# Hybrid network of attention, LoRA-expert, Mamba and quantised linear stages

A Trainium2 kernel in raw Bass, and a series of changes to it. Each change is traced through the code, then its result is given.

The kernel keeps the activations X in SBUF and runs eight stages in sequence: attention, expert layers, a Mamba layer and quantised linear layers. In the stages ATTN_A and ATTN_M every engine walks the same list STEPS: TensorE projects, scores and multiplies by V, ScalarE copies and exponentiates, VectorE reduces and normalises, GPSIMD finishes the bf16 splits and scales the outputs, and SP moves data by DMA. Buffers of different stages and steps share column ranges of one SBUF arena, and the eight PSUM banks are passed round by index. Semaphore counts order the engines; running counters such as xn_ready, tr_done and xt_ready carry the layer norm and transposes of the next stage into the tail of the current one.

## The inputs

The reference program's inputs, by name, type and shape:

~~~text
L0_attn_a_x: float32 [2, 512, 512]
L0_attn_a_wq: float32 [512, 512]
L0_attn_a_wk: float32 [512, 128]
L0_attn_a_wv: float32 [512, 128]
L0_attn_a_wo: float32 [512, 512]
L0_attn_b_W_in: float32 [2048, 512]
L0_attn_b_conv_w: float32 [1024, 4]
L0_attn_b_conv_b: float32 [1024]
L0_attn_b_W_x: float32 [64, 1024]
L0_attn_b_W_dt: float32 [1024, 32]
L0_attn_b_b_dt: float32 [1024]
L0_attn_b_A_log: float32 [1024, 16]
L0_attn_b_D: float32 [1024]
L0_attn_b_W_out: float32 [512, 1024]
L0_ffn_W_base: float32 [512, 512]
L0_ffn_b_base: float32 [512]
L0_ffn_W_gate: float32 [8, 512]
L0_ffn_A: float32 [8, 16, 512]
L0_ffn_B: float32 [8, 512, 16]
L1_attn_a_wq: float32 [512, 512]
L1_attn_a_wk: float32 [512, 16]
L1_attn_a_wv: float32 [512, 16]
L1_attn_a_wo: float32 [512, 512]
L1_attn_b_wq: float32 [512, 512]
L1_attn_b_bq: float32 [512]
L1_attn_b_wk: float32 [512, 512]
L1_attn_b_bk: float32 [512]
L1_attn_b_wv: float32 [512, 512]
L1_attn_b_bv: float32 [512]
L1_attn_b_wl: float32 [512, 512]
L1_attn_b_bl: float32 [512]
L1_ffn_qweight: int32 [64, 512]
L1_ffn_qzeros: int32 [4, 64]
L1_ffn_scales: float32 [4, 512]
L1_ffn_bias: float32 [512]
~~~

## The kernel

This version passes the check below. Parts that the changes do not touch are left out, as marked.

~~~python
import concourse.bass as bass
from concourse import mybir
from contextlib import ExitStack
F32 = mybir.dt.float32
BF16 = mybir.dt.bfloat16
I32 = mybir.dt.int32
ALU = mybir.AluOpType
ACT = mybir.ActivationFunctionType
AX = mybir.AxisListType
P = 128
BATCH, SEQ, DIM = 2, 512, 512
TOK = BATCH * SEQ
NT = TOK // P
NTB = NT // BATCH
KC = DIM // P
HEADS, HD = 32, 16
HPC = P // HD
D_IN, NSTATE, DT_RANK, CONV = 1024, 16, 32, 4
DTILES = D_IN // P
EXPERTS, LORA = 8, 16
ER = EXPERTS * LORA
FCAT = ER + EXPERTS
NEG = -1.0e30
SCALE = HD ** -0.5
LN_EPS, RMS_EPS = 1e-5, 1e-6
def hybrid_kernel(nc, x, a_wq, a_wk, a_wv, a_wo, m_win, m_convw, m_convb, m_wx, m_wdt, m_bdt, m_alog, m_d, m_group,
# ... lines 27 to 29 left out
    with ctx:
        def sb(name, shape, dt=F32):
            return ctx.enter_context(nc.sbuf_tensor(name, shape, dt))
        def sem(name):
            return ctx.enter_context(nc.semaphore(name))
        X = sb("X", [P, NT, DIM])
        XT = sb("XT", [P, KC, TOK])
# ... lines 37 to 51 left out
        ARENA = 37888
        arena = sb("arena", [P, ARENA])
        def at(off, n, dt=F32):
            v = arena[:, off:off + n]
            return v if dt == F32 else v.bitcast(dt)
        XN = at(9216, 4096).rearrange("p (t c) -> p t c", t=NT)
        PS = ctx.enter_context(nc.psum_tensor("PS", [P, 8, 512], F32))
# ... lines 59 to 72 left out
        ORDER = {s: [0, 2, 4, 6, 1, 3, 5, 7] if s == QUANT_1 else list(range(NT)) for s in range(8)}
        TR_BANK = {s: {FFN_1: 4, ATTN_H: 4, QUANT_1: 0}.get(s, 6) for s in range(8)}
        LINEAR = {FFN_0: 0, FFN_1: 1, QUANT_0: 2, QUANT_1: 3}
        class Own:
            def __init__(self, eng, s):
                self.eng, self.s, self.n = eng, s, 0
            def done(self, ins):
                self.n += 1
                ins.then_inc(self.s, 1)
                self.eng.wait_ge(self.s, self.n)
        def ln_stats(dve, own, s, p):
            t = ORDER[s][p]
            if s == 0:
                dve.wait_ge(x_loaded[t // NTB], 16)
            own.done(nc.vector.bn_stats(bn[:, t, :], X[:, t, :]))
            nc.vector.bn_aggr(mv[:, t, :], bn[:, t, :]).then_inc(ln_stat, 1)
        def ln_rstds(pool, own, s, positions=range(NT)):
            for p in positions:
                t = ORDER[s][p]
                pool.wait_ge(ln_stat, NT * s + p + 1)
                own.done(nc.gpsimd.tensor_scalar(rstd[:, t, :], mv[:, t, 1:2], LN_EPS, None, ALU.add))
                nc.gpsimd.tensor_tensor(rstd[:, t, :], rstd[:, t, :], minus_half[:, 0:1], ALU.pow).then_inc(ln_rstd, 1)
        def ln_apply(dve, s, p):
            t = ORDER[s][p]
            dve.wait_ge(ln_rstd, NT * s + p + 1)
            nc.vector.tensor_scalar(XN[:, t, :], X[:, t, :], mv[:, t, 0:1], rstd[:, t, :],
                                    ALU.subtract, ALU.mult).then_inc(xn_ready, 1)
        def layer_norm(dve, own, s):
            for t in range(NT):
                ln_stats(dve, own, s, t)
                if t >= 1:
                    ln_apply(dve, s, t - 1)
            ln_apply(dve, s, NT - 1)
        def transposes(pe, s, positions):
            for p in positions:
                t = ORDER[s][p]
                pe.wait_ge(xn_ready, NT * s + p + 1)
                if p >= 2:
                    pe.wait_ge(xt_ready, NT * s + p - 1)
                for k in range(KC):
                    last = nc.tensor.transpose(PS[:, TR_BANK[s] + p % 2, k * P:k * P + P], XN[:, t, k * P:k * P + P], ident[:, :])
                last.then_inc(tr_done, 1)
        def xt_copies(act, s, positions):
            for p in positions:
                t = ORDER[s][p]
                act.wait_ge(tr_done, NT * s + p + 1)
                nc.scalar.copy(XT[:, :, t * P:t * P + P],
                               PS[:, TR_BANK[s] + p % 2, :].rearrange("p (k n) -> p k n", k=KC)).then_inc(xt_ready, 1)
        def add_bias(pool, s, bias, loaded, n):
            pool.wait_ge(loaded, n)
            for p, t in enumerate(ORDER[s]):
                pool.wait_ge(xn_ready, NT * s + p + 1)
                nc.gpsimd.tensor_tensor(X[:, t, :], X[:, t, :], bias[:, :], ALU.add).then_inc(x_bias, 1)
        LAG = 2
        def transposes_behind(pe, nxt, p):
            if nxt is not None and p >= LAG:
                transposes(pe, nxt, (p - LAG,))
        KV = {ATTN_A: 8, ATTN_M: 1}
        DMA = 16
# ... lines 132 to 137 left out
                         o_in=[sem(f"o_in{s}{i}") for i in range(2)])
        split_q = {s: nc.dram_tensor(f"split_q{s}", [3, DIM, TOK], BF16, kind="Internal").ap() for s in KV}
        split_k = {s: nc.dram_tensor(f"split_k{s}", [3, KV[s] * HD, TOK], BF16, kind="Internal").ap() for s in KV}
        a_wo_sb = at(0, 2048).rearrange("p (k n) -> p k n", k=KC)
        a_wq_sb = at(2048, 2048).rearrange("p (k n) -> p k n", k=KC)
        a_wk_sb = at(4096, 512).rearrange("p (k n) -> p k n", k=KC)
        a_wv_sb = at(4608, 512).rearrange("p (k n) -> p k n", k=KC)
        o_raw = at(35840, 2048).rearrange("p (r n) -> p r n", r=4)
        den = at(2048, 1024).rearrange("p (r n) -> p r n", r=2)
        mt = at(3072, 512).bitcast(BF16).rearrange("p (r n) -> p r n", r=2)
        nmf = sb("nmf", [P, 4, 16])
        nmr = sb("nmr", [P, 4, 16])
        nm3 = sb("nm3", [P, 4, 3, 16], BF16)
        Q6 = at(5120, 16384).bitcast(BF16).rearrange("p (h n) -> p h n", h=HEADS)
        K6 = at(21504, 4096).bitcast(BF16).rearrange("p (g n) -> p g n", g=8)
        V = at(25600, 2048).rearrange("p (t g d) -> p t g d", t=NT, g=8)
        PT = at(27648, 4096).rearrange("p (r h n) -> p r h n", r=2, h=4)
        spl = at(27648, 1536).bitcast(BF16).rearrange("p (r k n) -> p r k n", r=2, k=3)
        rest = at(29184, 1024).rearrange("p (r n) -> p r n", r=2)
        OT = at(31744, 4096).rearrange("p (m n) -> p m n", m=KC)
        GH = 16
        GROUPS = BATCH * HEADS // GH
        FILLS = [(qt, h, n) for h4 in range(0, GH, 4) for qt, n in ((0, 4), (1, 2), (2, 1), (3, 1))
                 for h in range(h4, h4 + 4, n)]
        PROJ = [("k", 0, 0), ("k", 0, 1)] + [("q", m, b) for b in range(BATCH) for m in range(KC)]
        BACK = {ATTN_A: [6 + 6 * KC, 6 * KC], ATTN_M: [6 + 6 * KC, 6 * KC]}
        def attention_steps():
            steps = [("proj", i) for i in range(2 + KC)] + [("v", 0)]
            late = [("proj", 2 + KC + i) for i in range(KC)]
            for f in range(len(FILLS)):
                if f % 11 == 0:
                    steps.append(late.pop(0))
                steps.append(("fill", 0, f))
            steps.append(("nmt", 0))
            outs0 = [("out", t) for t in range(NTB)]
            per = GH // 4 * 8
            for g in range(GROUPS):
                f = 0
                for u in range(per):
                    steps.append(("st", g * per + u))
                    if u % 2 and g * per + u >= 3:
                        steps.append(("pv", (g * per + u - 3) // 2))
                        if (g * per + u - 3) // 2 % 8 == 1 and (g * per + u - 3) // 16 >= 1:
                            steps.append(("norm", (g * per + u - 3) // 16 - 1))
                    while g + 1 < GROUPS and f < len(FILLS) and f < 2.2 * (u + 1):
                        steps.append(("fill", g + 1, f))
                        f += 1
                    if g + 1 < GROUPS and u == 22:
                        steps.append(("nmt", g + 1))
                    if g == 2 and u % 4 == 0 and u >= 8 and outs0:
                        steps.append(outs0.pop(0))
            last = GROUPS * per // 2 - 1
            steps += [("pv", last)] + [("early", NTB + t) for t in range(NTB)] + [("next", 0), ("norm", last // 8)]
            steps += [("out", NTB + t) for t in range(NTB)]
            return steps
        STEPS = attention_steps()
        RING = [x for x in STEPS if x[0] in ("fill", "nmt", "out")]
        ABANKS = (0, 1, 6)
        NA = len(ABANKS)
        OB = 7
        def out_bank(t):
            return 2 + t - NTB if t >= NTB else ABANKS[ring_of(("out", t)) % NA]
        def ring_of(step):
            return RING.index(step)
        def attention_sp(sp, s):
            m, kv = am[s], KV[s]
            def send_back(i):
                kind, mm, b = PROJ[i]
                sp.wait_ge(m["spl_out"][i % 2], DMA * (i // 2 + 1))
                if kind == "k" and b == 0:
                    return
# ... lines 209 to 219 left out
            for step in STEPS:
                if step[0] == "proj":
# ... lines 222 to 226 left out
                    sp.dma_start(dst[:, :, b * SEQ:b * SEQ + SEQ].rearrange("k p n -> p k n"),
                                 spl[0:rows, i % 2, :, :]).then_inc(m["spl_out"][i % 2], DMA)
                    if i >= 1 and i != 2 + KC:
                        send_back(i - 1)
                    if i in (1 + KC, 1 + 2 * KC):
                        send_back(i)
                elif step[0] == "pv" and step[1] % 4 == 3:
# ... lines 234 to 237 left out
                    if c >= 2:
                        sp.wait_ge(m["norm"], c - 1)
                    for j in range(4):
                        r = hq % 2 * 64 + HD * j
# ... lines 242 to 245 left out
        def attention_pe(pe, s, nxt):
# ... lines 247 to 249 left out
            for step in STEPS:
                if step[0] == "proj":
                    i = step[1]
                    kind, mm, b = PROJ[i]
                    if i < LAG:
                        transposes(pe, s, (NT - LAG + i,))
                    pe.wait_ge(xt_ready, NT * s + (NTB if i == 0 else NT))
                    w = a_wk_sb[:, :, 0:kv * HD] if kind == "k" else a_wq_sb[:, :, mm * P:mm * P + P]
                    if i >= 4:
                        pe.wait_ge(m["rest"], i - 3)
                    for k in range(KC):
                        last = nc.tensor.matmul(PS[0:w.shape[2], 2 + i % 4, :], w[:, k, :], XT[:, k, b * SEQ:b * SEQ + SEQ],
                                                start=k == 0, stop=k == KC - 1)
                    last.then_inc(m["prj_ps"], 1)
                elif step[0] == "v":
                    for t in range(NT):
                        for k in range(KC):
                            last = nc.tensor.matmul(PS[:, 6 + t // 4, t % 4 * kv * HD:(t % 4 + 1) * kv * HD],
                                                    XT[:, k, t * P:t * P + P], a_wv_sb[:, k, 0:kv * HD],
                                                    start=k == 0, stop=k == KC - 1)
                        if t % 4 == 3:
                            last.then_inc(m["v_ps"], 1)
                elif step[0] == "fill":
# ... lines 273 to 283 left out
                    for e in range(n):
# ... lines 285 to 289 left out
                        last = nc.tensor.matmul(o[:, qt * P:w], identb[:, :], mask_qk[:, :], start=False, stop=True)
                    last.then_inc(m["fill"], 1)
                elif step[0] == "nmt":
                    g = step[1]
# ... lines 294 to 297 left out
                    for qt in range(4):
                        last = nc.tensor.transpose(o[0:48, qt * P:qt * P + P],
                                                   nm3[:, qt, :, :].rearrange("p k h -> p (k h)"), identb[:, :])
                    last.then_inc(m["fill"], 1)
                elif step[0] == "st":
                    u = step[1]
                    i, kt, pair = u // 8, u // 2 % 4, u % 2
                    b, hq = i // 8, i % 8
                    g = i // (GH // 4)
                    if u % (GH * 2) == 0:
                        pe.wait_ge(m["mt_in"][g % 2], DMA * 3 * (g // 2 + 1))
                    if u >= 2:
                        pe.wait_ge(m["exp"], u - 1)
                    k0, w = b * SEQ + kt * P, SEQ - kt * P
                    for e in range(2):
                        hh = 4 * hq + 2 * pair + e
                        o = PS[:, 2 + u % 2 * 2 + e, 0:w]
                        nc.tensor.matmul(o, K6[0:99, hh // group, k0:k0 + P], Q6[0:99, hh, k0:(b + 1) * SEQ],
                                         start=True, stop=False)
                        last = nc.tensor.matmul(o[:, 0:P], identb[:, :], mask_kq[:, :], start=False, stop=True)
                    last.then_inc(m["st"], 1)
                elif step[0] == "pv":
                    v = step[1]
# ... lines 321 to 329 left out
                    for j in range(4):
                        hh = 4 * hq + j
                        last = nc.tensor.matmul(PS[32 * j:32 * j + 32, OB, kt * P:SEQ],
                                                V[:, b * NTB + kt, hh // group, :], PT[:, v % 2, j, 0:w],
                                                start=kt == 0, stop=kt == 3, tile_position=(0, 32 * j))
                    last.then_inc(m["pv"], 1)
                elif step[0] == "out":
                    t = step[1]
                    if t < NTB:
                        pe.wait_ge(m["ring"], ring_of(step) - NA + 1)
                    pe.wait_ge(m["norm"], KC * (t // NTB + 1))
                    for k in range(0 if t < NTB else KC - 1, KC):
                        last = nc.tensor.matmul(PS[:, out_bank(t), :], OT[:, k, t * P:t * P + P], a_wo_sb[:, k, :],
                                                start=k == 0, stop=k == KC - 1)
                    last.then_inc(m["fill"], 1)
                    if t >= NTB:
                        transposes_behind(pe, nxt, t)
                elif step[0] == "early":
                    t = step[1]
                    pe.wait_ge(m["exp"], GROUPS * GH * 2)
                    pe.wait_ge(m["norm"], 2 * KC - 1)
                    for k in range(KC - 1):
                        nc.tensor.matmul(PS[:, out_bank(t), :], OT[:, k, t * P:t * P + P], a_wo_sb[:, k, :],
                                         start=k == 0, stop=False)
                elif step[0] == "next" and nxt is not None:
                    pe.wait_ge(m["ring"], len(RING) - NTB)
                    pe.wait_ge(m["o_sb"], HEADS // 4 * BATCH)
                    transposes(pe, nxt, range(LAG))
        def attention_act(act, s, nxt):
            m, kv = am[s], KV[s]
            for step in STEPS:
                if step[0] == "proj":
                    i = step[1]
                    if i < LAG:
                        xt_copies(act, s, (NT - LAG + i,))
                    rows = kv * HD if PROJ[i][0] == "k" else P
                    act.wait_ge(m["prj_ps"], i + 1)
                    if i >= 2:
                        act.wait_ge(m["spl_out"][i % 2], DMA * (i // 2))
                    nc.scalar.copy(spl[0:rows, i % 2, 0, :], PS[0:rows, 2 + i % 4, :]).then_inc(m["hi"], 1)
                elif step[0] == "next" and nxt is not None:
                    xt_copies(act, nxt, range(NT - LAG))
                elif step[0] == "v":
                    for n in range(2):
                        act.wait_ge(m["v_ps"], n + 1)
                        src = PS[:, 6 + n, 0:4 * kv * HD].rearrange("p (t g d) -> p t g d", t=4, g=kv)
                        for t in range(4):
                            last = nc.scalar.copy(V[:, 4 * n + t, 0:kv, 0:HD], src[:, t, :, :])
                        last.then_inc(m["v_sb"], 1)
                elif step[0] == "st":
                    u = step[1]
                    kt, pair, v = u // 2 % 4, u % 2, u // 2
                    w = SEQ - kt * P
                    act.wait_ge(m["st"], u + 1)
                    if u == 0:
                        act.wait_ge(m["spl_out"][0], DMA * (len(PROJ) // 2))
                        act.wait_ge(m["spl_out"][1], DMA * (len(PROJ) // 2))
                    if v >= 2:
                        act.wait_ge(m["pv"], v - 1)
                    nc.scalar.activation(PT[:, v % 2, 2 * pair:2 * pair + 2, 0:w], PS[:, 2 + u % 2 * 2:4 + u % 2 * 2, 0:w],
                                         ACT.Exp, scale=SCALE).then_inc(m["exp"], 1)
        def attention_dve(dve, own, s, nxt):
            m, kv = am[s], KV[s]
            for step in STEPS:
                if step[0] == "proj":
                    i = step[1]
                    rows = kv * HD if PROJ[i][0] == "k" else P
                    dve.wait_ge(m["hi"], i + 1)
                    if i >= 2:
                        dve.wait_ge(m["lo"], i - 1)
                    nc.vector.tensor_tensor(rest[0:rows, i % 2, :], PS[0:rows, 2 + i % 4, :], spl[0:rows, i % 2, 0, :],
                                            ALU.subtract).then_inc(m["rest"], 1)
                elif step[0] == "fill":
                    g, f = step[1:]
                    a = ring_of(step)
                    qt, h, n = FILLS[f]
                    dve.wait_ge(m["fill"], a + 1)
                    red = nc.vector.tensor_reduce(nmf[:, qt, h:h + n],
                                                  PS[:, ABANKS[a % NA], 0:n * (qt + 1) * P].rearrange("p (h n) -> p h n", h=n),
                                                  AX.X, ALU.max, negate=True)
                    red.then_inc(m["ring"], 1)
                    if f == len(FILLS) - 1:
                        dve.wait_ge(m["ring"], a + 1)
                        if g >= 1:
                            dve.wait_ge(m["fill"], ring_of(("nmt", g - 1)) + 1)
                        own.done(nc.vector.tensor_copy(nm3[:, :, 0, :], nmf[:, :, :]))
                        own.done(nc.vector.tensor_tensor(nmr[:, :, :], nmf[:, :, :], nm3[:, :, 0, :], ALU.subtract))
                        own.done(nc.vector.tensor_copy(nm3[:, :, 1, :], nmr[:, :, :]))
                        nc.vector.tensor_tensor(nm3[:, :, 2, :], nmr[:, :, :], nm3[:, :, 1, :],
                                                ALU.subtract).then_inc(m["nm3"], 1)
                        dve.wait_ge(m["nm3"], g + 1)
                elif step[0] == "nmt":
                    g = step[1]
                    a = ring_of(step)
                    dve.wait_ge(m["fill"], a + 1)
                    if g == 0:
                        dve.wait_ge(m["rest"], len(PROJ))
                        dve.wait_ge(m["prj_ps"], len(PROJ))
                    if g >= 2:
                        dve.wait_ge(m["mt_in"][g % 2], DMA * 3 * (g // 2))
                    nc.vector.tensor_copy(mt[0:48, g % 2, :],
                                          PS[:, ABANKS[a % NA], :].bitcast(BF16)[0:48, 0:SEQ]).then_inc(m["ring"], 1)
                elif step[0] == "pv" and step[1] % 4 == 3:
                    i = step[1] // 4
                    dve.wait_ge(m["pv"], step[1] + 1)
                    if i >= 4:
                        dve.wait_ge(m["norm"], i // 2 - 1)
                    nc.vector.tensor_copy(o_raw[:, i % 4, :], PS[:, OB, :]).then_inc(m["o_sb"], 1)
                elif step[0] == "norm":
                    c = step[1]
                    dve.wait_ge(m["o_in"][c % 2], DMA * 16 * (c // 2 + 1))
                    nc.vector.reciprocal(den[:, c % 2, :], den[:, c % 2, :]).then_inc(m["rden"], 1)
                elif step[0] == "out":
                    t = step[1]
                    a = ring_of(step)
                    dve.wait_ge(m["fill"], a + 1)
                    nc.vector.tensor_tensor(X[:, t, :], X[:, t, :], PS[:, out_bank(t), :], ALU.add).then_inc(m["ring"], 1)
                    dve.wait_ge(m["ring"], a + 1)
                    if nxt is not None:
                        ln_stats(dve, own, nxt, t)
                        if t > NTB:
# ... lines 451 to 457 left out
        def attention_pool(pool, own, s, nxt):
# ... lines 459 to 465 left out
            for step in STEPS:
                if step[0] == "proj":
                    i = step[1]
                    rows = kv * HD if PROJ[i][0] == "k" else P
                    pool.wait_ge(m["rest"], i + 1)
                    nc.gpsimd.tensor_copy(spl[0:rows, i % 2, 1, :], rest[0:rows, i % 2, :]).then_inc(m["mid"], 1)
                    pool.wait_ge(m["mid"], i + 1)
                    nc.gpsimd.tensor_tensor(spl[0:rows, i % 2, 2, :], rest[0:rows, i % 2, :], spl[0:rows, i % 2, 1, :],
                                            ALU.subtract).then_inc(m["lo"], 1)
                elif step[0] == "nmt":
                    g = step[1]
                    b, h0 = g * GH // HEADS, g * GH % HEADS
                    pool.wait_ge(m["ring"], ring_of(step) + 1)
                    for k in range(3):
                        pool.dma_start(Q6[96 + k:97 + k, h0:h0 + GH, b * SEQ:b * SEQ + SEQ],
                                     mt[GH * k:GH * k + GH, g % 2, :]).then_inc(m["mt_in"][g % 2], DMA)
                elif step[0] == "next" and nxt is not None:
                    ln_rstds(pool, own, nxt, range(NTB))
                elif step[0] == "norm":
                    c = step[1]
                    b, mm = c // KC, c % KC
                    pool.wait_ge(m["rden"], c + 1)
                    o = OT[:, mm, b * SEQ:b * SEQ + SEQ]
                    nc.gpsimd.tensor_tensor(o, o, den[:, c % 2, :], ALU.mult).then_inc(m["norm"], 1)
        ffn_names = ["h_ps", "h_sb", "hw", "hwt_ps", "hwt_sb", "logit", "exp"]
        fm = {s: {n: sem(f"{n}{s}") for n in ffn_names} for s in (FFN_0, FFN_1)}
        Hcat = at(27648, NT * FCAT).rearrange("p (t n) -> p t n", t=NT)
        HW = at(28736, NT * ER).rearrange("p (t n) -> p t n", t=NT)
        HWT = at(29760, NT * P).rearrange("p (t n) -> p t n", t=NT)
        rt = [at(30784 + 64 * i, 64).rearrange("p (t e) -> p t e", t=NT) for i in range(8)]
        r1 = [at(31296 + 8 * i, 8) for i in range(6)]
        def last_tiles(p, ahead=LAG):
            return (p + ahead,) if p in range(NT - LAG - ahead, NT - ahead) else ()
        def ffn_pe(pe, s, nxt):
# ... lines 500 to 510 left out
            def base(t):
                if t >= 3:
                    pe.wait_ge(x_done, NT * LINEAR[s] + t - 2)
                for k in range(KC):
                    nc.tensor.matmul(PS[:, 2 + t % 3, :], XT[:, k, t * P:t * P + P], Wf[:, k, :], start=k == 0, stop=False)
            base(0)
            base(1)
            for t in range(NT):
# ... lines 519 to 521 left out
                if t >= 2:
                    pe.wait_ge(m["hwt_sb"], t - 1)
                nc.tensor.transpose(PS[:, t % 2, 0:P], HW[:, t, :], ident[:, :]).then_inc(m["hwt_ps"], 1)
                if t + 2 < NT:
                    base(t + 2)
                pe.wait_ge(m["hwt_sb"], t + 1)
                nc.tensor.matmul(PS[:, 2 + t % 3, :], HWT[:, t, :], Wbt[:, :], start=False, stop=True).then_inc(out_ps, 1)
                transposes_behind(pe, nxt, t)
        def ffn_act(act, s, nxt):
            m = fm[s]
            for t in range(NT):
                xt_copies(act, s, last_tiles(t))
                act.wait_ge(m["h_ps"], t + 1)
                nc.scalar.copy(Hcat[:, t, :], PS[:, t % 2, 0:FCAT]).then_inc(m["h_sb"], 1)
            act.wait_ge(m["logit"], 1)
            nc.scalar.activation(rt[1], rt[0], ACT.Exp).then_inc(m["exp"], 1)
            for t in range(NT):
                act.wait_ge(m["hwt_ps"], t + 1)
                nc.scalar.copy(HWT[:, t, :], PS[:, t % 2, 0:P]).then_inc(m["hwt_sb"], 1)
                if nxt is not None and t >= LAG:
                    xt_copies(act, nxt, (t - LAG,))
        def ffn_dve(dve, own, s):
# ... lines 544 to 548 left out
            TT, TR, TS = nc.vector.tensor_tensor, nc.vector.tensor_reduce, nc.vector.tensor_scalar
# ... lines 550 to 579 left out
        def add_outputs(dve, own, s, banks, nxt):
            for p, t in enumerate(ORDER[s]):
                dve.wait_ge(out_ps, NT * LINEAR[s] + p + 1)
                dve.wait_ge(x_bias, NT * LINEAR[s] + p + 1)
                nc.vector.tensor_tensor(X[:, t, :], X[:, t, :], PS[:, banks[p % len(banks)], :], ALU.add).then_inc(x_done, 1)
                dve.wait_ge(x_done, NT * LINEAR[s] + p + 1)
                if nxt is not None:
                    ln_stats(dve, own, nxt, p)
                    if p >= 1:
                        ln_apply(dve, nxt, p - 1)
            if nxt is not None:
                ln_apply(dve, nxt, NT - 1)
# ... lines 592 to 597 left out
        def quant_loads(sp):
            src = g_qw.rearrange("(g q) n -> q g n", g=4)
            for q in range(16):
                sp.dma_start(qw_sb[8 * q:8 * q + 8, :, :], src[q, :, :].partition_broadcast(8)).then_inc(w_quant, DMA)
            sp.dma_start(qz_sb, g_qz.partition_broadcast(P)).then_inc(w_quant, DMA)
            sp.dma_start(sc_sb, g_sc.partition_broadcast(P)).then_inc(w_quant, DMA)
        def dequantise(dve, own):
            dve.wait_ge(consts, CONSTS)
            own.done(nc.vector.tensor_scalar(shift[:, :], part[:, :], 7, 2, ALU.bitwise_and, ALU.logical_shift_left))
            dve.wait_ge(w_quant, 19 * DMA)
            own.done(nc.vector.tensor_scalar(qw_sb, qw_sb, shift[:, 0:1], 15, ALU.arith_shift_right, ALU.bitwise_and))
            z8 = zeros.rearrange("p g (c s) -> p g c s", s=8)
            for j in range(8):
                own.done(nc.vector.tensor_scalar(z8[:, :, :, j], qz_sb, 4 * j, 15, ALU.arith_shift_right, ALU.bitwise_and))
            own.done(nc.vector.tensor_tensor(Wg[:, :, :], qw_sb, zeros, ALU.subtract))
            nc.vector.tensor_tensor(Wg[:, :, :], Wg[:, :, :], sc_sb, ALU.mult).then_inc(wg_ready, 1)
        def quant_pe(pe, s, nxt):
            pe.wait_ge(wg_ready, 1)
            for p, t in enumerate(ORDER[s]):
                transposes(pe, s, last_tiles(p, NT - 1 - LAG))
                pe.wait_ge(xt_ready, NT * s + p + 1)
                if p >= 4:
                    pe.wait_ge(x_done, NT * LINEAR[s] + p - 3)
                for k in range(KC):
                    last = nc.tensor.matmul(PS[:, QUANT_BANKS[s][p % 4], :], XT[:, k, t * P:t * P + P], Wg[:, k, :],
                                            start=k == 0, stop=k == KC - 1)
                last.then_inc(out_ps, 1)
                transposes_behind(pe, nxt, p)
        QUANT_BANKS = {QUANT_0: (0, 1, 2, 3), QUANT_1: (2, 3, 4, 5)}
        def quant_act(act, s, nxt):
            for p in range(NT):
                xt_copies(act, s, last_tiles(p, NT - 1 - LAG))
                if nxt is not None and p >= LAG:
                    xt_copies(act, nxt, (p - LAG,))
        ms_names = ["par", "wout", "prj_ps", "prj_free", "th", "xs", "ss_ps", "sq", "ms_ps", "rms", "sst",
                    "bc_out", "ex", "w1", "ln", "dt", "dA", "scn", "u", "hc", "y", "tz", "yg", "par2", "aexp", "amin", "r", "dtr", "diag"]
        mm_ = {n: sem(f"m_{n}") for n in ms_names}
        win_in = [sem(f"win_in{i}") for i in range(3)]
        bc_in = [sem(f"bc_in{i}") for i in range(4)]
        Wout = at(0, 4096).rearrange("p (k n) -> p k n", k=DTILES)
        Wx = at(4096, 512).rearrange("p (k n) -> p k n", k=DTILES)
# ... lines 639 to 652 left out
        U = len(ub)
        TG = 4
# ... lines 655 to 660 left out
        bc_dram = nc.dram_tensor("bc_dram", [BATCH, 2 * NSTATE, SEQ], F32, kind="Internal").ap()
        NCH = NSTATE // 2
        MRING = [("in", 0, i) for i in range(DTILES)]
# ... lines 664 to 669 left out
        def slot(kind, b, i):
            return MRING.index((kind, b, i))
        WIN = [x for x in MRING if x[0] in ("in", "gate")]
        def mamba_sp(sp):
            m = mm_
            sp.wait_ge(am[ATTN_A]["ring"], len(RING))
            sp.dma_start(convw, m_convw.rearrange("(i p) j -> p i j", p=P)).then_inc(m["par"], DMA)
            for dst, v in ((convb, m_convb), (bdt, m_bdt), (Dp, m_d)):
# ... lines 678 to 682 left out
            def load_win(n):
                kind, b, i = WIN[n]
                j = i + (DTILES if kind == "gate" else 0)
                if n >= 3:
                    sp.wait_ge(m["prj_ps"], slot(*WIN[n - 3]) + 1)
                sp.dma_start(win[:, n % 3, :, :],
                             m_win[:, j * P:j * P + P].rearrange("(k p) n -> p k n", p=P)).then_inc(win_in[n % 3], DMA)
# ... lines 690 to 708 left out
        def mamba_pe(pe, nxt):
            m = mm_
            transposes(pe, MAMBA, range(NT - LAG, NT))
            def free(R):
                if R >= 2:
                    pe.wait_ge(m["prj_free"], R - 1)
                return PS[:, 6 + R % 2, :]
            def project_step(kind, b, i, k):
                R, n = slot(kind, b, i), WIN.index((kind, b, i))
                if k == 0:
                    pe.wait_ge(win_in[n % 3], DMA * (n // 3 + 1))
                    if R < 2:
                        pe.wait_ge(xt_ready, NT * MAMBA + NT - LAG + R + 1)
                    free(R)
                last = nc.tensor.matmul(PS[:, 6 + R % 2, :], win[:, n % 3, k, :], XT[:, k, b * SEQ:b * SEQ + SEQ],
                                        start=k == 0, stop=k == KC - 1)
                if k == KC - 1:
                    last.then_inc(m["prj_ps"], 1)
            def project(kind, b, i):
                for k in range(KC):
                    project_step(kind, b, i, k)
            def state_inputs(b, i):
                if b == 0 and i == 0:
                    pe.wait_ge(m["par"], 8 * DMA)
                pe.wait_ge(m["xs"], DTILES * b + i + 1)
                last = nc.tensor.matmul(PS[0:64, 4, :], Wx[:, i, :], xs_[b][:, i, :], start=i == 0, stop=i == DTILES - 1)
                if i == DTILES - 1:
                    last.then_inc(m["ss_ps"], 1)
            def output(b, t):
                o = free(slot("out", b, t))
                for i in range(DTILES):
                    last = nc.tensor.matmul(o, xs_[b][:, i, t * P:t * P + P], Wout[:, i, :],
                                            start=i == 0, stop=i == DTILES - 1)
                last.then_inc(m["prj_ps"], 1)
            for i in range(DTILES):
                project("in", 0, i)
                if i >= 2:
                    state_inputs(0, i - 2)
            for b in range(BATCH):
                state_inputs(b, DTILES - 2)
                state_inputs(b, DTILES - 1)
                pe.wait_ge(m["sq"], b + 1)
                nc.tensor.matmul(PS[0:64, 5, :], group_mean, sq, start=True, stop=True).then_inc(m["ms_ps"], 1)
                pe.wait_ge(m["sst"], b + 1)
                pe.wait_ge(m["par2"], DMA)
                for i in range(DTILES):
                    nc.tensor.matmul(free(slot("dt", b, i)), Wdt[0:DT_RANK, i * P:i * P + P], ssT[0:DT_RANK, :],
                                     start=True, stop=True).then_inc(m["prj_ps"], 1)
                for i in range(DTILES):
                    k = b * DTILES + i
# ... lines 759 to 782 left out
        def mamba_act(act, own):
# ... lines 784 to 786 left out
            def skip_term(k):
                if k >= 2:
                    act.wait_ge(m["y"], NCH * (k - 1))
                i = k % DTILES
                nc.scalar.activation(diag[:, k % 2, :], ident[:, :], ACT.Identity, scale=Dp[:, i:i + 1]).then_inc(m["diag"], 1)
# ... lines 792 to 794 left out
            for b in range(BATCH):
# ... lines 796 to 805 left out
                for i0 in range(0, DTILES, TG):
                    for i in range(i0, i0 + TG):
                        R = slot("dt", b, i)
                        act.wait_ge(m["prj_ps"], R + 1)
                        if i >= TG:
                            act.wait_ge(m["dt"], b * DTILES + i - TG + 1)
                        T = tmp[:, i % TG, 0, :]
# ... lines 813 to 820 left out
                for i in range(DTILES):
                    k = b * DTILES + i
                    for c in range(NCH):
# ... lines 824 to 832 left out
                        if c == NCH - 1:
                            R = slot("gate", b, i)
                            act.wait_ge(m["prj_ps"], R + 1)
                            if k:
                                act.wait_ge(m["yg"], k)
# ... lines 838 to 859 left out
        def mamba_dve(dve, own, nxt):
            m = mm_
            TT, TS, STT = nc.vector.tensor_tensor, nc.vector.tensor_scalar, nc.vector.scalar_tensor_tensor
# ... lines 863 to 870 left out
            def silu(b, i):
                dve.wait_ge(m["th"], b * DTILES + i + 1)
                STT(xs_[b][:, i, :], tmp[:, i % TG, 0, :], 1.0, xs_[b][:, i, :], ALU.add, ALU.mult).then_inc(m["xs"], 1)
            def convolution(b, i):
                xs, R = xs_[b], slot("in", b, i)
                dve.wait_ge(m["prj_ps"], R + 1)
                ps = PS[:, 6 + R % 2, :]
                own.done(TS(xs[:, i, :], ps, convw[:, i, 3:4], convb[:, i:i + 1], ALU.mult, ALU.add))
                for j in (2, 1):
                    own.done(STT(xs[:, i, 3 - j:SEQ], ps[:, 0:SEQ - 3 + j], convw[:, i, j:j + 1], xs[:, i, 3 - j:SEQ],
                                 ALU.mult, ALU.add))
                STT(xs[:, i, 3:SEQ], ps[:, 0:SEQ - 3], convw[:, i, 0:1], xs[:, i, 3:SEQ],
                    ALU.mult, ALU.add).then_inc(m["prj_free"], 1)
                if i:
                    silu(b, i - 1)
            def gated(k):
                b, i = k // DTILES, k % DTILES
                xs, R = xs_[b], slot("gate", b, i)
                dve.wait_ge(m["tz"], k + 1)
                STT(tz, tz, 1.0, PS[:, 6 + R % 2, :], ALU.add, ALU.mult).then_inc(m["prj_free"], 1)
                dve.wait_ge(m["y"], NCH * (k + 1))
                dve.wait_ge(m["prj_free"], R + 1)
                STT(xs[:, i, :], PS[:, 4 + k % 2, :], 0.5, tz, ALU.mult, ALU.mult).then_inc(m["yg"], 1)
            for i in range(DTILES):
                convolution(0, i)
            for b in range(BATCH):
# ... lines 897 to 936 left out
                for t in range(NTB):
                    tt = b * NTB + t
                    R = slot("out", b, t)
                    dve.wait_ge(m["prj_ps"], R + 1)
                    TT(X[:, tt, :], X[:, tt, :], PS[:, 6 + R % 2, :], ALU.add).then_inc(m["prj_free"], 1)
                    dve.wait_ge(m["prj_free"], R + 1)
# ... lines 943 to 955 left out
        HALF = P
        HM = 4096
        split_h = nc.dram_tensor("heads_qkv", [3, DIM, TOK], F32, kind="Internal").ap()
        QKV = [at(2 * HM * i, 2 * HM).rearrange("p (h t) -> p h t", h=HEADS) for i in range(3)]
        token_head = lambda off: at(off, HM).rearrange("p (t g) -> p t g", t=HALF)
        VG = [token_head(6 * HM), token_head(2 * HM)]
        PRT = [token_head(8 * HM), token_head(3 * HM)]
        PR = token_head(7 * HM)
        CT = [token_head(0), token_head(HM)]
# ... lines 965 to 969 left out
        BT = 512 // HEADS
        NB = HALF // BT
        HPROJ = [(i, b, mm) for i in range(3) for b in range(BATCH) for mm in range(KC)]
        NP = len(HPROJ)
# ... lines 974 to 988 left out
        def heads_sp(sp):
            m = hm
            sp.wait_ge(am[ATTN_M]["ring"], len(RING))
            for i, w in enumerate((h_wq, h_wk, h_wv)):
                sp.dma_start(hw[i], w.rearrange("(k p) n -> p k n", p=P)).then_inc(m["w"], DMA)
            sp.dma_start(hb, h_bias).then_inc(m["w"], DMA)
            for u, (i, b, mm) in enumerate(HPROJ):
                sp.wait_ge(m["stg"], u + 1)
                sp.dma_start(split_h[i, mm * P:mm * P + P, b * SEQ:b * SEQ + SEQ], stg[:, u % 2, :]).then_inc(h_out[u % 2], DMA)
                if mm < KC - 1:
                    continue
# ... lines 1000 to 1009 left out
        def heads_pool(pool, own):
            m = hm
            pool.wait_ge(am[ATTN_M]["ring"], len(RING))
            nc.gpsimd.memset(QKV[2][:, :, :], 0.0).then_inc(m["zero"], 1)
            for e in range(2 * NB):
                pool.wait_ge(m["rs"], e + 1)
                sl = slice(e % NB * BT, e % NB * BT + BT)
                nc.gpsimd.tensor_tensor(PR[:, sl, :], PR[:, sl, :], hsum[:, sl].unsqueeze(2).broadcast_to([P, BT, HEADS]),
                                        ALU.mult).then_inc(m["p"], 1)
        def heads_pe(pe, nxt):
            m = hm
            pe.wait_ge(m["w"], 4 * DMA)
            for kind, u in heads_order(nxt):
                if kind == "next":
                    transposes(pe, nxt, (u,))
                elif kind == "proj":
# ... lines 1026 to 1031 left out
                    for k in range(KC):
                        last = nc.tensor.matmul(PS[:, u % 4, :], hw[i][:, k, mm * P:mm * P + P],
                                                XT[:, k, b * SEQ:b * SEQ + SEQ], start=k == 0, stop=k == KC - 1)
                    last.then_inc(m["prj_ps"], 1)
                elif kind == "s":
                    if u == 0:
# ... lines 1038 to 1076 left out
        def heads_act(act, nxt):
            m = hm
            act.wait_ge(m["w"], 4 * DMA)
            for kind, u in heads_order(nxt):
                if kind == "next":
                    xt_copies(act, nxt, (u,))
                elif kind == "proj":
                    i, b, mm = HPROJ[u]
                    if u < LAG:
                        xt_copies(act, ATTN_H, (NT - LAG + u,))
                    act.wait_ge(m["prj_ps"], u + 1)
                    if u >= 2:
                        act.wait_ge(h_out[u % 2], DMA * (u // 2))
# ... lines 1090 to 1102 left out
        def heads_dve(dve, own, nxt):
            m = hm
            TT, TR = nc.vector.tensor_tensor, nc.vector.tensor_reduce
# ... lines 1106 to 1157 left out
        CONSTS = 6
        block = ctx.enter_context(nc.Block())
        def attention_weights(sp, s, wq, wk, wv, wo):
            kw = wk.shape[1]
            for dst, w in ((a_wk_sb[:, :, 0:kw], wk), (a_wq_sb, wq), (a_wv_sb[:, :, 0:kw], wv), (a_wo_sb, wo)):
                sp.dma_start(dst, w.rearrange("(k p) n -> p k n", p=P)).then_inc(am[s]["w"], DMA)
        DONE = {1: (am[ATTN_A]["ring"], len(RING)), 2: (x_done, NT * LINEAR[FFN_0] + NT), 3: (mm_["prj_free"], len(MRING)),
# ... lines 1165 to 1255 left out
        def _(pe):
            pe.wait_ge(consts, CONSTS)
            transposes(pe, ATTN_A, range(NT - LAG))
            attention_pe(pe, ATTN_A, FFN_0)
            ffn_pe(pe, FFN_0, MAMBA)
            mamba_pe(pe, FFN_1)
            ffn_pe(pe, FFN_1, ATTN_M)
            attention_pe(pe, ATTN_M, QUANT_0)
            quant_pe(pe, QUANT_0, ATTN_H)
            heads_pe(pe, QUANT_1)
            quant_pe(pe, QUANT_1, None)
# ... lines 1267 to 1288 left out
def kernel(**inputs):
    import numpy as _np
    import concourse.bacc as _bacc
    from concourse import mybir as _mybir
    from concourse.bass_utils import run_bass_kernel_spmd as _run
    nc = _bacc.Bacc("TRN2", target_bir_lowering=False, num_devices=1)
    arrays = {f"in_{k}": _np.ascontiguousarray(v) for k, v in _laid_out(inputs).items()}
    args = [nc.dram_tensor(k, a.shape, _mybir.dt.from_np(a.dtype), kind="ExternalInput").ap() for k, a in arrays.items()]
    args.append(nc.dram_tensor("out_x", (BATCH, SEQ, DIM), _mybir.dt.float32, kind="ExternalOutput").ap())
    hybrid_kernel(nc, *args)
    r = _run(nc, [arrays], core_ids=[0])
    return r.results[0]["out_x"]
~~~

## The check

Each version is built for the chip and then run in the instruction-level simulator with its race detector on. The run must end, and the outputs must be finite and agree with the reference within bounds. A version can fail by a data race (a PSUM bank conflict among them), a semaphore race, a deadlock, NaN or inf, wrong values, a read of memory that it has not written, or a refusal by the build. The simulator fills memory that was never written with NaN and refuses most reads of bytes that still belong to an earlier tile.

## Change 1, to the kernel above

~~~diff
--- before.py
+++ after.py
@@ -423,8 +423,7 @@
                     a = ring_of(step)
                     dve.wait_ge(m["fill"], a + 1)
                     if g == 0:
-                        dve.wait_ge(m["rest"], len(PROJ))
-                        dve.wait_ge(m["prj_ps"], len(PROJ))
+                        dve.wait_ge(m["prj_ps"], 2)
                     if g >= 2:
                         dve.wait_ge(m["mt_in"][g % 2], DMA * 3 * (g // 2))
                     nc.vector.tensor_copy(mt[0:48, g % 2, :],
~~~

The change replaces the waits of the "nmt" step of group 0 in attention_dve, on all of m["rest"] and m["prj_ps"], with one wait for m["prj_ps"] to reach 2. Two things are to be checked: whether every projection matmul has read a_wq_sb before mt is written over it, and whether the loads of den over a_wq_sb come after the last projection.

`PROJ` has 10 entries, and `attention_steps` places all ten "proj" steps before ("nmt", 0). `mt` takes arena columns 3072-3584, inside `a_wq_sb` (2048-4096), which projections 2 to 9 read. At projection 9 DVE passes `dve.wait_ge(m["hi"], i + 1)`, a count of 10, and ACT makes that tenth copy only after `act.wait_ge(m["prj_ps"], i + 1)`, also 10. So all ten projections have read their weights before DVE writes `mt`. The score banks lose nothing either: Pool awaits `rest` 10 at projection 9 before issuing the `mt` DMA, and score 0 awaits that DMA through `mt_in`.

SP loads `den` (2048-3072) in its branch for "pv" steps with `step[1] % 4 == 3`, the first being pv 3. By then it has passed projection 9, where `send_back(i)` opens with a wait for 80 on `spl_out[1]`: the DMAs carrying the splits of projections 1, 3, 5, 7 and 9 have landed. Those DMAs stand before ("nmt", 0), so the removed waits took no part in them, and the order holds.

Verdict: it passes the check.

Result: the version passed the check.

## Change 2, on top of change 1

~~~diff
--- before.py
+++ after.py
@@ -144,7 +144,7 @@
         a_wv_sb = at(4608, 512).rearrange("p (k n) -> p k n", k=KC)
         o_raw = at(35840, 2048).rearrange("p (r n) -> p r n", r=4)
         den = at(2048, 1024).rearrange("p (r n) -> p r n", r=2)
-        mt = at(3072, 512).bitcast(BF16).rearrange("p (r n) -> p r n", r=2)
+        mt = at(4096, 512).bitcast(BF16).rearrange("p (r n) -> p r n", r=2)
         nmf = sb("nmf", [P, 4, 16])
         nmr = sb("nmr", [P, 4, 16])
         nm3 = sb("nm3", [P, 4, 3, 16], BF16)
@@ -152,8 +152,8 @@
         K6 = at(21504, 4096).bitcast(BF16).rearrange("p (g n) -> p g n", g=8)
         V = at(25600, 2048).rearrange("p (t g d) -> p t g d", t=NT, g=8)
         PT = at(27648, 4096).rearrange("p (r h n) -> p r h n", r=2, h=4)
-        spl = at(27648, 1536).bitcast(BF16).rearrange("p (r k n) -> p r k n", r=2, k=3)
-        rest = at(29184, 1024).rearrange("p (r n) -> p r n", r=2)
+        spl = at(33280, 1536).bitcast(BF16).rearrange("p (r k n) -> p r k n", r=2, k=3)
+        rest = at(34816, 1024).rearrange("p (r n) -> p r n", r=2)
         OT = at(31744, 4096).rearrange("p (m n) -> p m n", m=KC)
         GH = 16
         GROUPS = BATCH * HEADS // GH
@@ -164,11 +164,7 @@
         def attention_steps():
             steps = [("proj", i) for i in range(2 + KC)] + [("v", 0)]
             late = [("proj", 2 + KC + i) for i in range(KC)]
-            for f in range(len(FILLS)):
-                if f % 11 == 0:
-                    steps.append(late.pop(0))
-                steps.append(("fill", 0, f))
-            steps.append(("nmt", 0))
+            steps += late[:2] + [("fill", 0, f) for f in range(len(FILLS))] + [("nmt", 0)] + late[2:]
             outs0 = [("out", t) for t in range(NTB)]
             per = GH // 4 * 8
             for g in range(GROUPS):
@@ -177,17 +173,21 @@
                     steps.append(("st", g * per + u))
                     if u % 2 and g * per + u >= 3:
                         steps.append(("pv", (g * per + u - 3) // 2))
-                        if (g * per + u - 3) // 2 % 8 == 1 and (g * per + u - 3) // 16 >= 1:
-                            steps.append(("norm", (g * per + u - 3) // 16 - 1))
+                        v = (g * per + u - 3) // 2
+                        if v >= 8 and v % 8 in (2, 3, 4, 5):
+                            steps.append(("rden", v // 8 - 1, v % 8 - 2))
+                        if v >= 8 and v % 8 == 5:
+                            steps.append(("norm", v // 8 - 1))
                     while g + 1 < GROUPS and f < len(FILLS) and f < 2.2 * (u + 1):
                         steps.append(("fill", g + 1, f))
                         f += 1
                     if g + 1 < GROUPS and u == 22:
                         steps.append(("nmt", g + 1))
-                    if g == 2 and u % 4 == 0 and u >= 8 and outs0:
+                    if g == 2 and u % 4 == 0 and u >= 16 and outs0:
                         steps.append(outs0.pop(0))
             last = GROUPS * per // 2 - 1
-            steps += [("pv", last)] + [("early", NTB + t) for t in range(NTB)] + [("next", 0), ("norm", last // 8)]
+            steps += [("pv", last)] + [("early", NTB + t) for t in range(NTB)] + [("next", 0)]
+            steps += [("rden", last // 8, j) for j in range(4)] + [("norm", last // 8)]
             steps += [("out", NTB + t) for t in range(NTB)]
             return steps
         STEPS = attention_steps()
@@ -258,7 +258,7 @@
                     if i >= 4:
                         pe.wait_ge(m["rest"], i - 3)
                     for k in range(KC):
-                        last = nc.tensor.matmul(PS[0:w.shape[2], 2 + i % 4, :], w[:, k, :], XT[:, k, b * SEQ:b * SEQ + SEQ],
+                        last = nc.tensor.matmul(PS[0:w.shape[2], 2 + (i + 2) % 4, :], w[:, k, :], XT[:, k, b * SEQ:b * SEQ + SEQ],
                                                 start=k == 0, stop=k == KC - 1)
                     last.then_inc(m["prj_ps"], 1)
                 elif step[0] == "v":
@@ -308,6 +308,8 @@
                         pe.wait_ge(m["mt_in"][g % 2], DMA * 3 * (g // 2 + 1))
                     if u >= 2:
                         pe.wait_ge(m["exp"], u - 1)
+                    else:
+                        pe.wait_ge(m["rest"], len(PROJ) - 2 + 2 * u)
                     k0, w = b * SEQ + kt * P, SEQ - kt * P
                     for e in range(2):
                         hh = 4 * hq + 2 * pair + e
@@ -366,7 +368,7 @@
                     act.wait_ge(m["prj_ps"], i + 1)
                     if i >= 2:
                         act.wait_ge(m["spl_out"][i % 2], DMA * (i // 2))
-                    nc.scalar.copy(spl[0:rows, i % 2, 0, :], PS[0:rows, 2 + i % 4, :]).then_inc(m["hi"], 1)
+                    nc.scalar.copy(spl[0:rows, i % 2, 0, :], PS[0:rows, 2 + (i + 2) % 4, :]).then_inc(m["hi"], 1)
                 elif step[0] == "next" and nxt is not None:
                     xt_copies(act, nxt, range(NT - LAG))
                 elif step[0] == "v":
@@ -381,9 +383,6 @@
                     kt, pair, v = u // 2 % 4, u % 2, u // 2
                     w = SEQ - kt * P
                     act.wait_ge(m["st"], u + 1)
-                    if u == 0:
-                        act.wait_ge(m["spl_out"][0], DMA * (len(PROJ) // 2))
-                        act.wait_ge(m["spl_out"][1], DMA * (len(PROJ) // 2))
                     if v >= 2:
                         act.wait_ge(m["pv"], v - 1)
                     nc.scalar.activation(PT[:, v % 2, 2 * pair:2 * pair + 2, 0:w], PS[:, 2 + u % 2 * 2:4 + u % 2 * 2, 0:w],
@@ -397,7 +396,7 @@
                     dve.wait_ge(m["hi"], i + 1)
                     if i >= 2:
                         dve.wait_ge(m["lo"], i - 1)
-                    nc.vector.tensor_tensor(rest[0:rows, i % 2, :], PS[0:rows, 2 + i % 4, :], spl[0:rows, i % 2, 0, :],
+                    nc.vector.tensor_tensor(rest[0:rows, i % 2, :], PS[0:rows, 2 + (i + 2) % 4, :], spl[0:rows, i % 2, 0, :],
                                             ALU.subtract).then_inc(m["rest"], 1)
                 elif step[0] == "fill":
                     g, f = step[1:]
~~~

The change moves mt, spl and rest, rotates the projection banks, reorders projections, norms and outputs, adds "rden" steps and replaces ACT's wait at the first score with PE waits. Two things are to be checked: whether spl and rest are last read before OT is written over them, and whether mt, at its new offset, is written only after the last read of a_wk_sb.

`spl` now takes columns 33280-34816 and `rest` 34816-35840. `OT` chunks 0 and 1 lie below 33280; chunk 2, from 33792, is the first to overlap. SP loads it at pv 19, having awaited 80 on each `spl_out` in `send_back(8)` and `send_back(9)`, and then `norm` 1. Pool issues norm 0 behind its last split, and a Pool core starts an instruction after its share of the one before (the Trainium skill's GPSIMD page), so Pool's reads are over. DVE's reads precede `rest` 10, which Pool awaited.

`mt` now covers 4096-4608, exactly `a_wk_sb`. Only projections 0 and 1 read that, and `dve.wait_ge(m["prj_ps"], 2)` counts them. `a_wq_sb` ends at 4096, so projections 8 and 9 still find it whole.

Projections 6, 7 use banks 2, 3 and 8, 9 use 4, 5; scores 0 and 1 take these pairs after `rest` 8 and 10. `PT` ends at 31744, clear of `spl`. Norm 3 stands at u of 13, before the outputs from 16.

Verdict: it passes the check.

Result: the version passed the check.

## Change 3, to the kernel above

~~~diff
--- before.py
+++ after.py
@@ -626,7 +626,7 @@
         QUANT_BANKS = {QUANT_0: (0, 1, 2, 3), QUANT_1: (2, 3, 4, 5)}
         def quant_act(act, s, nxt):
             for p in range(NT):
-                xt_copies(act, s, last_tiles(p, NT - 1 - LAG))
+                xt_copies(act, s, last_tiles(p))
                 if nxt is not None and p >= LAG:
                     xt_copies(act, nxt, (p - LAG,))
         ms_names = ["par", "wout", "prj_ps", "prj_free", "th", "xs", "ss_ps", "sq", "ms_ps", "rms", "sst",
~~~

The change makes quant_act copy the last two transposed tiles of its own stage at positions 4 and 5 instead of 1 and 2. Two things are to be checked: whether each xt_ready count that quant_pe awaits implies that the tile it reads is in XT, and whether the waits on tr_done and xt_ready between transposes and xt_copies can all be met in the new order.

`last_tiles(p)` yields position 6 at p of 4 and 7 at p of 5. With a next stage, ACT's order from a count of NT*s+6 is: next 0 and 1 (making +7, +8), own 6 (+9), next 2 (+10), own 7 (+11), next 3, 4, 5. The bare wait at p of 6, for +7, no longer names own 6. But at p of 4 `transposes_behind` has PE transpose next 2, which waits for `xt_ready` at +9, so own 6 is in `XT`. At p of 6 next 4 waits for +11, so own 7 is there before p of 7 reads it. With no next stage the counts +7 and +8 are own 6 and 7 themselves.

PE transposes own 6 and 7 at p of 1 and 2, needing only +5 and +6, then next 0 and 1 without waiting on newer copies. ACT's first four copies need `tr_done` +9, +10, +7 and +11; the last comes from next 2, which needs only own 6. Next 3 needs +10, next 4 +11, next 5 +12, each from an ACT copy whose transpose is already issued. All waits can be met.

Verdict: it passes the check.

Result: the version passed the check.

## Change 4, to the kernel above

~~~diff
--- before.py
+++ after.py
@@ -258,7 +258,7 @@
                     if i >= 4:
                         pe.wait_ge(m["rest"], i - 3)
                     for k in range(KC):
-                        last = nc.tensor.matmul(PS[0:w.shape[2], 2 + i % 4, :], w[:, k, :], XT[:, k, b * SEQ:b * SEQ + SEQ],
+                        last = nc.tensor.matmul(PS[0:w.shape[2], 2 + (i + 2) % 4, :], w[:, k, :], XT[:, k, b * SEQ:b * SEQ + SEQ],
                                                 start=k == 0, stop=k == KC - 1)
                     last.then_inc(m["prj_ps"], 1)
                 elif step[0] == "v":
@@ -308,6 +308,8 @@
                         pe.wait_ge(m["mt_in"][g % 2], DMA * 3 * (g // 2 + 1))
                     if u >= 2:
                         pe.wait_ge(m["exp"], u - 1)
+                    else:
+                        pe.wait_ge(m["rest"], len(PROJ) - 2 + 2 * u)
                     k0, w = b * SEQ + kt * P, SEQ - kt * P
                     for e in range(2):
                         hh = 4 * hq + 2 * pair + e
~~~

The change rotates by two the PS bank into which attention_pe writes each projection and makes the first two score steps wait on m["rest"]. Two things are to be checked: whether the first two score steps overwrite only banks whose projections have been consumed, and whether attention_act and attention_dve read each projection from the bank that attention_pe wrote.

Scores 0 and 1 write banks 2, 3 and 4, 5. With `2 + (i + 2) % 4` PE puts projections 6 and 7 in banks 2 and 3, and 8 and 9 in banks 4 and 5. The new waits ask for `rest` 8 and 10, so by count DVE's subtractions for those projections have run before their banks are overwritten.

For the readers, take projection 0 of the first stage. PE writes it to bank 4 and raises `prj_ps` to 1. ACT passes `act.wait_ge(m["prj_ps"], i + 1)` and copies from `PS[0:rows, 2 + i % 4, :]`, which is bank 2. PE fills bank 2 with projection 2, behind projection 1, and projection 1 waits for `xt_ready` at NT*s+8. That eighth copy is ACT's own `xt_copies` at its projection 1 step, queued behind this read, and ScalarE's queue is strict FIFO (the Trainium skill's PSUM page). So at the read PE has used banks 6 and 7 for transposes and bank 4 for projection 0; ACT splits a bank 2 that holds no projection and was never written.

Verdict: it reads memory that it has not written, or goes out of bounds.

Result: the version read memory that it had not written, or went out of bounds.

~~~text
RuntimeError: Attempt to read data for psum tensor PS (id: 1) accessed memory that's uninitialized
~~~

## Change 5, to the kernel above

~~~diff
--- before.py
+++ after.py
@@ -152,8 +152,8 @@
         K6 = at(21504, 4096).bitcast(BF16).rearrange("p (g n) -> p g n", g=8)
         V = at(25600, 2048).rearrange("p (t g d) -> p t g d", t=NT, g=8)
         PT = at(27648, 4096).rearrange("p (r h n) -> p r h n", r=2, h=4)
-        spl = at(27648, 1536).bitcast(BF16).rearrange("p (r k n) -> p r k n", r=2, k=3)
-        rest = at(29184, 1024).rearrange("p (r n) -> p r n", r=2)
+        spl = at(33280, 1536).bitcast(BF16).rearrange("p (r k n) -> p r k n", r=2, k=3)
+        rest = at(34816, 1024).rearrange("p (r n) -> p r n", r=2)
         OT = at(31744, 4096).rearrange("p (m n) -> p m n", m=KC)
         GH = 16
         GROUPS = BATCH * HEADS // GH
~~~

The change moves spl and rest from the range of PT to that of OT in the arena. Two things are to be checked: whether all reads of spl and rest are complete before the first DMA that writes OT over them, and whether nothing live from the preceding stage occupies the new range when the first projection is split.

`spl` becomes 33280-34816 and `rest` 34816-35840, while `OT` gives each of its four rows 1024 columns from 31744. Chunk 0 is 31744-32256 and chunk 1 is 32768-33280, both below `spl`; chunk 2, from 33792, is the first load over it. SP reaches that load at pv 19. At projection 9 it ran `send_back(8)` and `send_back(9)`, which await 80 on `spl_out[0]` and `spl_out[1]`, so its DMAs out of `spl` are over. `sp.wait_ge(m["norm"], c - 1)` then asks for norm 0, which Pool issues behind its last split, and Pool had awaited `rest` 10, behind DVE's last read of `spl`. Each Pool core finishes its share of one instruction before the next (the Trainium skill's GPSIMD page), so all reads are complete.

The first attention stage starts from `XN`, at 9216-13312. The second follows FFN_1, whose printed arena buffers run from `Hcat` at 27648 to the end of `r1` at 31344. Both stop short of 33280, and `rest` ends where `o_raw` begins, at 35840. No live buffer among those printed shares the range.

Verdict: it passes the check.

Result: the version passed the check.
